# A change to a kernel

A Trainium2 kernel in raw Bass. Each change is traced through the code before it is run; then its result is given, and at the end why.

## The inputs

From the reference program:

~~~python
kernel_name = 'mk_hybrid_d1_jaxref_r8_ac3e63'
~~~

The reference program's inputs, by name, type and shape:

~~~text
L0_attn_a_x: float32 [16, 512, 128]
L0_attn_a_qkv_w: float32 [128, 384]
L0_attn_a_qkv_b: float32 [384]
L0_attn_a_out_w: float32 [128, 128]
L0_attn_a_out_b: float32 [128]
L0_attn_b_qkv_w: float32 [128, 384]
L0_attn_b_qkv_b: float32 [384]
L0_attn_b_out_w: float32 [128, 128]
L0_attn_b_out_b: float32 [128]
L0_ffn_ln_gamma: float32 [128]
L0_ffn_ln_beta: float32 [128]
L0_ffn_fc1_q: int32 [128, 512]
L0_ffn_fc1_scales: float32 [1, 512]
L0_ffn_fc1_bias: float32 [512]
L0_ffn_fc2_q: int32 [512, 128]
L0_ffn_fc2_scales: float32 [4, 128]
L0_ffn_fc2_bias: float32 [128]
~~~

## The kernel

This version passes the check below. Parts that the changes do not touch are left out, as marked.

~~~python
from contextlib import ExitStack
import concourse.bass as bass
from concourse import mybir
from concourse.alu_op_type import AluOpType as ALU
F32 = mybir.dt.float32
BF16 = mybir.dt.bfloat16
I32 = mybir.dt.int32
ACT = mybir.ActivationFunctionType
AX_X = mybir.AxisListType.X
P = 128
BATCH, TOK, D = 16, 512, 128
HEADS, HD = 16, 8
FF = 512
LAYERS = 2
ITEMS = LAYERS * BATCH
R = TOK // P
QUADS = 4
FC = FF // P
UNITS = HEADS * R
SLOTS = QUADS * R
QK_ROWS = 8
MAX_ROW = 7
VCOLS = 32
SCALE = HD ** -0.5
EPS = 1e-5
RING = 3
HALVES_SWAPPED = [p ^ (HD // 2) for p in range(32)]
PBUF = 4
def per_row(bias):
    return bias.rearrange("u (o n) -> u o n", o=1).to_broadcast([P, R, D])
def wait_past(eng, sem, value):
    if not isinstance(value, int) or value > 0:
        eng.wait_ge(sem, value)
def pass_alone(eng, passed):
    eng.sem_inc(passed, 1)
def ring_before(i):
    return i - RING if i >= RING else [63, 61, 62][i] - UNITS
def stages(T):
    return dict(ln=0 <= T + 3 < ITEMS, proj=0 <= T + 2 < ITEMS, mx=0 <= T + 1 < ITEMS,
                attn=0 <= T < ITEMS, out=0 <= T - 1 < ITEMS, ffn=0 <= T - 2 < ITEMS, next_ln=0 <= T + 4 < ITEMS, first_proj=T + 2 == 0)
STEADY = dict(ln=True, proj=True, mx=True, attn=True, out=True, ffn=True, next_ln=True, first_proj=False)
HT_SLOT, XT_SLOT, FC1_SLOTS, QK_SLOTS, OUT_SLOT, FC2_SLOTS, V_SLOT = 1, 0, [2, 5, 6, 8], [3, 4], 9, [10, 11], 15
MAXT_SLOTS = [13, 13, 14, 7]
O_SLOTS = [5, 9, 13, 1]
PART_SLOTS = [(0, 0, 7), (1, 0, 9), (1, 1, 10)]
Q_PART2_SLOT = 8
LOOP_FROM, LOOP_TO = 4, 28
FIRST, LAST = -3, ITEMS + 1
def run_bodies(eng, body, before={}):
    for T in range(FIRST, LOOP_FROM):
        if T in before:
            before[T]()
        body(T, T % 2, stages(T))
    with eng.Fori(LOOP_FROM // 2, LOOP_TO // 2) as u:
        body(2 * u, 0, STEADY)
        body(2 * u + 1, 1, STEADY)
    for T in range(LOOP_TO, LAST + 1):
        body(T, T % 2, stages(T))
def hybrid_layers(nc, x, w_attn, b_qk, b_v, b_out, gamma, beta, fc1_q, fc1_s, fc1_b, fc2_q, fc2_s, fc2_b,
                  cos_t, sin_t, ident_t, out):
    with ExitStack() as ctx:
        def sb(name, shape, dt=F32):
            return ctx.enter_context(nc.sbuf_tensor(name, shape, dt))
        def ps(name, shape, dt=F32):
            return ctx.enter_context(nc.psum_tensor(name, shape, dt))
        def sem(name):
            return ctx.enter_context(nc.semaphore(name))
        hidden = nc.dram_tensor("hidden", (BATCH, P, R * D), F32, kind="Internal").ap()
        qk_dram = nc.dram_tensor("qk_dram", (2, P, QK_ROWS, TOK), BF16, kind="Internal").ap()
        o_dram = nc.dram_tensor("o_dram", (QUADS, 4, VCOLS, TOK), F32, kind="Internal").ap()
        l_dram = nc.dram_tensor("l_dram", (P, TOK // HD), F32, kind="Internal").ap()
        ident = sb("ident", [P, P])
        ident_bf = sb("ident_bf", [P, P], BF16)
# ... lines 74 to 87 left out
        w1 = sb("w1", [P, FF])
        w2 = sb("w2", [P, FC, D])
        fc1_bias = sb("fc1_bias", [P, FC])
        fc1_bias_half = sb("fc1_bias_half", [P, FC])
# ... lines 92 to 95 left out
        x_in = sb("x_in", [P, R, D])
        xn = sb("xn", [P, R, D])
# ... lines 98 to 105 left out
        q_stack = [sb(f"q_stack{i}", [P, HEADS // 2, TOK], BF16) for i in range(2)]
        k_stack = [sb(f"k_stack{i}", [P, HEADS // 2, TOK], BF16) for i in range(2)]
        v_sb = [sb(f"v_sb{i}", [P, R, HEADS, VCOLS]) for i in range(2)]
        neg_max = sb("neg_max", [P, QUADS, R, 2, 2])
        max_parts = sb("max_parts", [P, 2, R, 2, 3, 2], BF16)
        max_rest = sb("max_rest", [P, R, 2, 2])
        max_rows = sb("max_rows", [12, 2, TOK], BF16)
        probs = sb("probs", [P, PBUF, 4, TOK])
        o_sb = sb("o_sb", [P, 2, TOK])
        l_sb = sb("l_sb", [P, TOK // HD])
        l_inv = sb("l_inv", [P, TOK // HD])
        l_bc = sb("l_bc", [P, TOK])
        attn_raw = sb("attn_raw", [P, TOK])
# ... lines 119 to 124 left out
        hT = sb("hT", [P, TOK])
        fc1_y = sb("fc1_y", [P, 2, TOK])
        fc1_t = sb("fc1_t", [P, 2, TOK])
# ... lines 128 to 131 left out
        LN_IN, LN_A, LN_B = range(3)
        stats = sb("stats", [P, 3, R, 6])
        mean_var = sb("mean_var", [P, 3, R, 2])
        var_eps = sb("var_eps", [P, 3, R])
        rstd = sb("rstd", [P, 3, R])
        s_bank = [ps(f"s_bank{i}", [P, TOK]) for i in range(RING)]
        t_bank = [ps(f"t_bank{i}", [P, TOK]) for i in range(RING)]
        o_bank = ps("o_bank", [P, TOK])
        misc = ps("misc", [P, TOK])
        misc_bf = misc[:, 0:TOK // 2].bitcast(BF16)
        tables_loaded = sem("tables_loaded")
        const_loaded = sem("const_loaded")
        fill_ready = sem("fill_ready")
        fill_written = sem("fill_written")
        dve_setup = sem("dve_setup")
        pool_setup = sem("pool_setup")
# ... lines 148 to 172 left out
        s_max = sem("s_max")
        max_split = sem("max_split")
        maxT_ready = sem("maxT_ready")
        maxT_copied = sem("maxT_copied")
        max_rows_loaded = [sem(f"max_rows_loaded{g}") for g in range(QUADS)]
# ... lines 178 to 190 left out
        out_ready = sem("out_ready")
        x1_done = sem("x1_done")
        hT_ready = sem("hT_ready")
        hT_copied = sem("hT_copied")
        fc1_ready = sem("fc1_ready")
        fc1_copied = sem("fc1_copied")
        silu_done = sem("silu_done")
        x2_base_done = sem("x2_base_done")
        fc2_ready = sem("fc2_ready")
        x2_done = sem("x2_done")
        stored = sem("stored")
        sp_passed = sem("sp_passed")
        dve_passed = sem("dve_passed")
# ... lines 204 to 206 left out
        def rotate(eng, side, b):
            n = 4 * b + 2 * side
            eng.wait_ge(lin_copied, 2 * b + side + 1)
            wait_past(eng, rope_sum, 2 * b + side)
            eng.tensor_tensor(rope_a[:, :], lin[side][:, :], cos_sb[:, :], ALU.mult).then_inc(rope_done, 1)
            eng.wait_ge(swap_done, 2 * b + side + 1)
            eng.tensor_tensor(rope_b[:, :], swapped[side][:, :], sin_sb[:, :], ALU.mult).then_inc(rope_done, 1)
            eng.wait_ge(rope_done, n + 2)
            wait_past(eng, part_rest, 4 * (b - 1) + 2 * side + 1)
            eng.tensor_tensor(rotated[side][:, :], rope_a[:, :], rope_b[:, :], ALU.add).then_inc(rope_sum, 1)
        def part_subtract(eng, side, n, b):
            if side == 0 and n == 1:
                eng.wait_ge(q_part2_copied, b + 1)
            else:
                eng.wait_ge(part_copied, 3 * b + side + n + 1)
            if n == 0:
                eng.tensor_tensor(rest[side][:, :], rotated[side][:, :], parts[side][:, 0, :],
                                  ALU.subtract).then_inc(part_rest, 1)
            else:
                eng.tensor_tensor(parts[side][:, 2, :], rest[side][:, :], parts[side][:, 1, :],
                                  ALU.subtract).then_inc(part_rest, 1)
        @block.sync
        def _(sp):
            def load_qk_weights(layer):
                sp.dma_start(w_qk[:, :, :], w_attn[layer, :, 0:2, :]).then_inc(qk_w_loaded, 16)
                sp.dma_start(qk_bias[:, :], b_qk[layer]).then_inc(qk_w_loaded, 16)
            def load_v_weights(layer):
                sp.dma_start(w_v[:, :], w_attn[layer, :, 2, :]).then_inc(v_w_loaded, 16)
                sp.dma_start(v_bias[:, :, :], per_row(b_v[layer:layer + 1])).then_inc(v_w_loaded, 16)
            def load_out_weights(layer):
                sp.dma_start(w_out[:, :], w_attn[layer, :, 3, :]).then_inc(out_w_loaded, 16)
                sp.dma_start(out_bias[:, :, :], per_row(b_out[layer:layer + 1])).then_inc(out_w_loaded, 16)
            def rows_of(b, layer):
                return x[b] if layer == 0 else hidden[b - BATCH]
            def max_rows_in(b, par, g):
                sp.wait_ge(maxT_copied, 4 * b + g + 1)
                for s in range(2):
                    sp.dma_start(q_stack[par][64 * s + MAX_ROW:64 * s + MAX_ROW + 3 * HD:HD, 2 * g:2 * g + 2, :],
                                 max_rows[6 * s:6 * s + 6, g % 2, :]).then_inc(max_rows_loaded[g], 16)
            def o_out(b, g):
                if g == 0:
                    wait_past(sp, l_loaded, 16 * b)
                    wait_past(sp, o_loaded, 16 * b)
                sp.wait_ge(o_copied, 4 * b + g + 1)
                sp.dma_start(o_dram[g].rearrange("j c n -> (j c) n"), o_sb[:, g % 2, :]).then_inc(o_written[g % 2], 16)
            def stack_in(b, par, g):
                wait_past(sp, t_ready, UNITS * (b - 2) + 16 * (g + 1))
                for side, dst in ((0, q_stack[par]), (1, k_stack[par])):
                    src = qk_dram[side].rearrange("(p s d) t n -> p (s d t) n", s=2, d=HD)
                    sp.dma_start(dst[:, 2 * g:2 * g + 2, :],
                                 src[2 * g:2 * g + 2].rearrange("p r n -> r p n")).then_inc(stack_loaded[g], 16)
            def body(T, par, on, in_layer=0, res_layer=0, store_layer=0, reload_qk=False, reload_v=False,
# ... lines 259 to 271 left out
                if on["out"]:
# ... lines 273 to 277 left out
                    wait_past(sp, l_inverted, b)
                    sp.dma_start(l_sb[:, :], o_dram[:, :, HD, :].rearrange("g j (a n) -> (g j) a n", a=HD)).then_inc(l_loaded, 16)
                    wait_past(sp, attn_scaled, b)
                    sp.dma_start(attn_raw[:, :], o_dram[:, :, 0:HD, :].rearrange("g j d n -> (g j) d n")).then_inc(o_loaded, 16)
                if on["attn"]:
                    wait_past(sp, x_biased_done, T)
                    if res_layer:
                        sp.wait_ge(stored, 16 * (T - BATCH + 1))
                    pass_alone(sp, sp_passed)
                    sp.dma_start(x_res[:, :, :].rearrange("p r d -> p (r d)"), rows_of(T, res_layer)).then_inc(x_res_loaded, 16)
                if on["out"]:
                    b = T - 1
                    sp.wait_ge(l_inverted, b + 1)
                    wait_past(sp, l_bc_loaded, 16 * b)
                    sp.dma_start(l_dram, l_inv[:, :]).then_inc(l_written, 16)
                    sp.wait_ge(l_written, 16 * (b + 1))
                    sp.dma_start(l_bc[:, :], l_dram.rearrange("(h a) (o n) -> h o (a n)", a=HD, o=1)
                                 .to_broadcast([HEADS, HD, TOK])).then_inc(l_bc_loaded, 16)
                if on["attn"]:
                    o_out(T, 0)
                    max_rows_in(T, par, 3)
                if on["proj"]:
                    b = T + 2
                    for g in range(QUADS):
                        wait_past(sp, stack_loaded[g], 32 * b)
                    sp.wait_ge(part_rest, 4 * b + 2)
                    qp, kp = parts
# ... lines 305 to 314 left out
                if on["ffn"]:
                    b = T - 2
                    sp.wait_ge(x2_done, b + 1)
                    pass_alone(sp, sp_passed)
                    dst = hidden[b] if store_layer == 0 else out[b - BATCH]
                    sp.dma_start(dst, x2[:, :, :].rearrange("p r d -> p (r d)")).then_inc(stored, 16)
                if on["mx"]:
                    max_rows_in(T + 1, 1 - par, 0)
                if on["proj"]:
                    b = T + 2
                    sp.wait_ge(parts_written, 96 * (b + 1))
                    stack_in(b, par, 0)
                    stack_in(b, par, 1)
                if on["mx"]:
                    max_rows_in(T + 1, 1 - par, 1)
                if on["attn"]:
                    o_out(T, 2)
                if on["mx"]:
                    max_rows_in(T + 1, 1 - par, 2)
                if on["attn"]:
                    if reload_out:
                        sp.wait_ge(out_ready, BATCH)
                        sp.wait_ge(x_biased_done, BATCH)
                        load_out_weights(1)
                        sp.wait_ge(out_w_loaded, 64)
                    sp.sem_inc(out_w_ok, 1)
                if on["next_ln"]:
                    b = T + 4
                    wait_past(sp, ln_norm[LN_IN], b)
                    if in_layer:
                        sp.wait_ge(stored, 16 * (b - BATCH + 1))
                    pass_alone(sp, sp_passed)
                    sp.dma_start(x_in[:, :, :].rearrange("p r d -> p (r d)"), rows_of(b, in_layer)).then_inc(x_in_loaded, 16)
                if on["proj"]:
                    stack_in(T + 2, par, 2)
                    stack_in(T + 2, par, 3)
            def single(T):
                body(T, T % 2, stages(T), in_layer=int(T + 4 >= BATCH), res_layer=int(T >= BATCH),
                     store_layer=int(T - 2 >= BATCH), reload_qk=T + 2 == BATCH, reload_v=T + 1 == BATCH, reload_out=T == BATCH)
            sp.dma_start(x_in[:, :, :].rearrange("p r d -> p (r d)"), rows_of(0, 0)).then_inc(x_in_loaded, 16)
            load_qk_weights(0)
            for dst, src in ((ident, ident_t), (cos_sb, cos_t), (sin_sb, sin_t)):
                sp.dma_start(dst[:, :], src).then_inc(tables_loaded, 16)
            sp.wait_ge(fill_ready, 2)
            for s in range(2):
                sp.dma_start(qk_dram[s, :, MAX_ROW, :], fill[:, s, :]).then_inc(fill_written, 16)
            load_v_weights(0)
            load_out_weights(0)
            sp.wait_ge(qk_w_loaded, 32)
            sp.wait_ge(v_w_loaded, 32)
            sp.wait_ge(out_w_loaded, 32)
            sp.wait_ge(fill_written, 32)
            for T in range(FIRST, LOOP_FROM):
                single(T)
            with sp.Fori(LOOP_FROM // 2, 6) as u:
                body(2 * u, 0, STEADY)
                body(2 * u + 1, 1, STEADY)
            for T in range(12, BATCH + 2):
                single(T)
# ... lines 374 to 376 left out
            for T in range(LOOP_TO, LAST + 1):
                single(T)
            sp.wait_ge(stored, 16 * ITEMS)
        @block.tensor
        def _(pe):
            last_misc = [None]
            def misc_free():
                if last_misc[0] is not None:
                    wait_past(pe, *last_misc[0])
            def body(T, par, on):
                def score_max_pair(g, qt, a):
                    b = T + 1
                    if qt == 0 and a == 0:
                        pe.wait_ge(stack_loaded[g], 32 * (b + 1))
                    for s in range(2):
                        i = 16 * g + 4 * qt + 2 * a + s
                        wait_past(pe, s_max, UNITS * b + ring_before(i) + 1)
                        rows = slice(64 * s, 64 * s + 64)
                        nc.tensor.matmul(s_bank[i % RING][:, :], q_stack[1 - par][rows, 2 * g + a, qt * P:(qt + 1) * P],
                                         k_stack[1 - par][rows, 2 * g + a, :], start=True, stop=True).then_inc(s_ready, 1)
                def score_exp_pair(g, kc, a):
                    b = T
                    if kc == 0 and a == 0:
                        pe.wait_ge(max_rows_loaded[g], 32 * (b + 1))
                    for s in range(2):
                        i = 16 * g + 4 * kc + 2 * a + s
                        wait_past(pe, exp_done, UNITS * b + ring_before(i) + 1)
                        rows = slice(64 * s, 64 * s + 64)
                        nc.tensor.matmul(t_bank[i % RING][:, :], k_stack[par][rows, 2 * g + a, kc * P:(kc + 1) * P],
                                         q_stack[par][rows, 2 * g + a, :], start=True, stop=True).then_inc(t_ready, 1)
                def weighted_sum(b, vpar, k):
                    g, kc = divmod(k, R)
                    if k == 0:
                        pe.wait_ge(v_done, b + 1)
                    if kc == 0:
                        wait_past(pe, o_copied, 4 * b + g)
                    pe.wait_ge(exp_done, UNITS * b + 4 * (k + 1))
                    for j in range(4):
                        mm = nc.tensor.matmul(o_bank[32 * j:32 * j + 32, :], v_sb[vpar][:, kc, 4 * g + j, :],
                                              probs[:, k % PBUF, j, :], start=kc == 0, stop=kc == R - 1)
                    mm.then_inc(pv_done, 1)
                def transpose_rows(src, b, normed, ready, copied):
                    pe.wait_ge(normed, b + 1)
                    misc_free()
                    for r in range(R):
                        mm = nc.tensor.transpose(misc[:, r * P:(r + 1) * P], src[:, r, :], ident[:, :])
                    mm.then_inc(ready, 1)
                    last_misc[0] = (copied, b + 1)
                def project_qk(n):
                    b = T + 2
                    if n == 0:
                        pe.wait_ge(qk_w_ok, b + 1)
                        pe.wait_ge(xT_copied, b + 1)
                    misc_free()
                    nc.tensor.matmul(misc[:, :], w_qk[:, n, :], xnT[par][:, :], start=True, stop=True).then_inc(qk_ready, 1)
                    last_misc[0] = (lin_copied, 2 * b + n + 1)
                def project_v():
                    b = T + 1
                    pe.wait_ge(v_w_ok, b + 1)
                    misc_free()
                    for r in range(R):
                        mm = nc.tensor.matmul(misc[:, r * P:(r + 1) * P], xnT[1 - par][:, r * P:(r + 1) * P], w_v[:, :],
                                              start=True, stop=True)
                    mm.then_inc(v_ready, 1)
                    last_misc[0] = (v_done, b + 1)
                def max_to_rows(b, g):
                    pe.wait_ge(max_split, 16 * b + 4 * g + 4)
                    misc_free()
                    for r in range(R):
                        mm = nc.tensor.transpose(misc_bf[0:12, r * P:(r + 1) * P],
                                                 max_parts[:, g % 2, r, :, :, :].rearrange("p s n a -> p (s n a)"), ident_bf[:, :])
                    mm.then_inc(maxT_ready, 1)
                    last_misc[0] = (maxT_copied, 4 * b + g + 1)
                def project_out():
                    b = T - 1
                    pe.wait_ge(attn_scaled, b + 1)
                    pe.wait_ge(out_w_ok, b + 1)
                    misc_free()
                    for r in range(R):
                        mm = nc.tensor.matmul(misc[:, r * P:(r + 1) * P], attnT[:, r * P:(r + 1) * P], w_out[:, :],
                                              start=True, stop=True)
                    mm.then_inc(out_ready, 1)
                    last_misc[0] = (x1_done, b + 1)
                def fc1(c):
                    b = T - 2
                    if c == 0:
                        pe.wait_ge(hT_copied, b + 1)
                    misc_free()
                    nc.tensor.matmul(misc[:, :], w1[:, c * P:(c + 1) * P], hT[:, :], start=True, stop=True).then_inc(fc1_ready, 1)
                    last_misc[0] = (fc1_copied, 4 * b + c + 1)
                def fc2(r):
                    b = T - 2
                    if r == 0:
                        pe.wait_ge(silu_done, 4 * (b + 1))
                        misc_free()
                    for c in range(FC):
                        mm = nc.tensor.matmul(misc[:, r * P:(r + 1) * P], act_sb[:, c, r * P:(r + 1) * P], w2[:, c, :],
                                              start=c == 0, stop=c == FC - 1)
                    if r == R - 1:
                        mm.then_inc(fc2_ready, 1)
                        last_misc[0] = (x2_done, b + 1)
                if not isinstance(T, int) or T == LOOP_TO:
                    last_misc[0] = (v_done, T + 1)
                for k in range(SLOTS):
# ... lines 481 to 493 left out
                    if k == OUT_SLOT and on["out"]:
                        project_out()
                    if k in FC2_SLOTS and on["ffn"]:
                        fc2(2 * FC2_SLOTS.index(k))
                    if k == V_SLOT and on["mx"]:
                        project_v()
                    if k == MAXT_SLOTS[3] and on["attn"]:
                        max_to_rows(T, 3)
                    if k == MAXT_SLOTS[0] and on["mx"]:
                        max_to_rows(T + 1, 0)
                    if k == MAXT_SLOTS[2] and on["mx"]:
                        max_to_rows(T + 1, 2)
                    if on["attn"]:
                        score_exp_pair(g, n, 1)
                    if on["mx"]:
                        score_max_pair(g, n, 1)
                    if k == MAXT_SLOTS[1] and on["mx"]:
                        max_to_rows(T + 1, 1)
                    if k in FC2_SLOTS and on["ffn"]:
                        fc2(2 * FC2_SLOTS.index(k) + 1)
                    if k == 0 and on["out"]:
                        weighted_sum(T - 1, 1 - par, SLOTS - 1)
                    if k > 0 and on["attn"]:
                        weighted_sum(T, par, k - 1)
            run_bodies(pe, body, {FIRST + 1: lambda: pe.wait_ge(tables_loaded, 16 * n_tables),
                                  FIRST + 2: lambda: pe.wait_ge(dve_setup, 4)})
        @block.scalar
        def _(act):
# ... lines 522 to 526 left out
            ):
                act.dma_start(dst, src).then_inc(const_loaded, 16)
            def body(T, par, on):
                def exps(k, a):
                    if a == 0:
                        wait_past(act, pv_done, 16 * T + k + 1 - PBUF)
                    for s in range(2):
                        i = 4 * k + 2 * a + s
                        act.wait_ge(t_ready, UNITS * T + i + 1)
                        nc.scalar.activation(probs[:, k % PBUF, 2 * a + s, :], t_bank[i % RING][:, :], ACT.Exp,
                                             scale=SCALE).then_inc(exp_done, 1)
                def max_rows_copy(b, g):
                    act.wait_ge(maxT_ready, 4 * b + g + 1)
                    wait_past(act, max_rows_loaded[(g + 2) % 4], 32 * (b + g // 2))
                    nc.scalar.copy(max_rows[:, g % 2, :], misc_bf[0:12, :]).then_inc(maxT_copied, 1)
                def o_copy(b, g):
                    act.wait_ge(pv_done, 16 * b + 4 * (g + 1))
                    wait_past(act, o_written[g % 2], 32 * b + 16 * (g // 2))
                    nc.scalar.copy(o_sb[:, g % 2, :], o_bank[:, :]).then_inc(o_copied, 1)
                def part_copy(side, n):
                    b = T + 2
                    if side == 0 and n == 0:
                        wait_past(act, parts_written, 96 * b)
                    if n == 0:
                        act.wait_ge(rope_sum, 2 * b + side + 1)
                    else:
                        act.wait_ge(part_rest, 4 * b + 3)
                    src = rotated[side] if n == 0 else rest[side]
                    nc.scalar.copy(parts[side][:, n, :], src[:, :]).then_inc(part_copied, 1)
                def add_bias(side):
                    b = T + 2
                    act.wait_ge(qk_ready, 2 * b + side + 1)
                    wait_past(act, rope_done, 4 * (b - 1) + 2 * side + 2)
                    nc.scalar.activation(lin[side][:, :], misc[:, :], ACT.Identity,
                                         bias=qk_bias[:, side:side + 1]).then_inc(lin_copied, 1)
                def silu_terms(c):
                    b = T - 2
                    act.wait_ge(fc1_ready, 4 * b + c + 1)
                    wait_past(act, silu_done, 4 * b + c - 1)
                    nc.scalar.activation(fc1_y[:, c % 2, :], misc[:, :], ACT.Identity, bias=fc1_bias[:, c:c + 1])
                    nc.scalar.activation(fc1_t[:, c % 2, :], misc[:, :], ACT.Tanh, bias=fc1_bias_half[:, c:c + 1],
                                         scale=0.5).then_inc(fc1_copied, 1)
                for k in range(SLOTS):
                    if on["attn"]:
                        exps(k, 0)
                    if k == O_SLOTS[3] and on["out"]:
                        o_copy(T - 1, 3)
# ... lines 574 to 577 left out
                    if k == XT_SLOT and on["proj"]:
                        b = T + 2
                        act.wait_ge(xT_ready, b + 1)
                        wait_past(act, v_ready, b - 1)
                        nc.scalar.copy(xnT[par][:, :], misc[:, :]).then_inc(xT_copied, 1)
                    if k in QK_SLOTS and on["proj"]:
                        add_bias(QK_SLOTS.index(k))
                    if k == HT_SLOT and on["ffn"]:
                        b = T - 2
                        act.wait_ge(hT_ready, b + 1)
                        wait_past(act, fc1_ready, 4 * b)
                        nc.scalar.activation(hT[:, :], misc[:, :], ACT.Identity, bias=beta_sb[:, 0:1],
                                             scale=gamma_sb[:, 0:1]).then_inc(hT_copied, 1)
                    if k == MAXT_SLOTS[3] and on["attn"]:
                        max_rows_copy(T, 3)
                    if k == MAXT_SLOTS[0] and on["mx"]:
                        max_rows_copy(T + 1, 0)
                    if k == MAXT_SLOTS[2] and on["mx"]:
                        max_rows_copy(T + 1, 2)
                    for side, n, slot in PART_SLOTS:
                        if k == slot and on["proj"]:
                            part_copy(side, n)
                    if on["attn"]:
                        exps(k, 1)
                    if k == MAXT_SLOTS[1] and on["mx"]:
                        max_rows_copy(T + 1, 1)
            run_bodies(act, body, {FIRST + 2: lambda: act.wait_ge(dve_setup, 4)})
        @block.vector
        def _(dve):
            nc.vector.memset(fill[:, 0, :], 0.0).then_inc(fill_ready, 1)
            nc.vector.memset(fill[:, 1, :], 1.0).then_inc(fill_ready, 1)
            def prepare():
                dve.wait_ge(pool_setup, 5)
# ... lines 611 to 613 left out
                nc.vector.scalar_tensor_tensor(out=w1[:, :], in0=q1_int[:, :], scalar=-128.0, in1=s1[:, :],
                                               op0=ALU.add, op1=ALU.mult).then_inc(dve_setup, 1)
                nc.vector.scalar_tensor_tensor(out=w2[:, :, :], in0=q2_int[:, :, :], scalar=-128.0, in1=s2[:, :, :],
                                               op0=ALU.add, op1=ALU.mult).then_inc(dve_setup, 1)
                dve.wait_ge(dve_setup, 2)
                nc.vector.tensor_scalar(w2[:, :, :], w2[:, :, :], 0.25, None, ALU.mult).then_inc(dve_setup, 1)
                nc.vector.tensor_scalar(fc1_bias_half[:, :], fc1_bias[:, :], 0.5, None, ALU.mult)
                nc.vector.tensor_scalar(fc2_bias_half[:, :, :], fc2_bias_in[:, :, :], 0.5, None, ALU.mult).then_inc(dve_setup, 1)
            def layer_norm_stats(which, src, b):
                for r in range(R):
                    st = nc.vector.bn_stats(stats[:, which, r, :], src[:, r, :])
                st.then_inc(ln_stat[which], 1)
            def layer_norm_variance(which, b):
                dve.wait_ge(ln_stat[which], 3 * b + 1)
                pass_alone(dve, dve_passed)
                for r in range(R):
                    ag = nc.vector.bn_aggr(mean_var[:, which, r, :], stats[:, which, r, :])
                ag.then_inc(ln_stat[which], 1)
                dve.wait_ge(ln_stat[which], 3 * b + 2)
                nc.vector.tensor_scalar(var_eps[:, which, :], mean_var[:, which, :, 1], EPS, None, ALU.add)\
                    .then_inc(ln_stat[which], 1)
            def layer_norm_apply(which, dst, src, b):
                dve.wait_ge(ln_rstd[which], b + 1)
                for r in range(R):
                    nm = nc.vector.tensor_scalar(dst[:, r, :], src[:, r, :], mean_var[:, which, r, 0:1],
                                                 rstd[:, which, r:r + 1], ALU.subtract, ALU.mult)
                nm.then_inc(ln_norm[which], 1)
            def body(T, par, on):
                def maxima(k, a):
                    b = T + 1
                    g, qt = divmod(k, R)
                    if qt == 0 and a == 0:
                        wait_past(dve, max_split, 16 * (b - 1) + 4 * g + 2)
                    for s in range(2):
                        i = 4 * k + 2 * a + s
                        dve.wait_ge(s_ready, UNITS * b + i + 1)
                        nc.vector.tensor_reduce(neg_max[:, g, qt, s, a:a + 1], s_bank[i % RING][:, :], AX_X, ALU.max,
                                                negate=True).then_inc(s_max, 1)
                def swap_halves(side):
                    b = T + 2
                    wait_past(dve, rope_done, 4 * (b - 1) + 2 * side + 2)
                    dve.wait_ge(lin_copied, 2 * b + side + 1)
                    pass_alone(dve, dve_passed)
                    nc.vector.stream_shuffle(swapped[side][:, :], lin[side][:, :], HALVES_SWAPPED).then_inc(swap_done, 1)
                def silu(c):
                    b = T - 2
                    dve.wait_ge(fc1_copied, 4 * b + c + 1)
                    if c == 0:
                        wait_past(dve, fc2_ready, b)
                    nc.vector.scalar_tensor_tensor(out=act_sb[:, c, :], in0=fc1_t[:, c % 2, :], scalar=1.0,
                                                   in1=fc1_y[:, c % 2, :], op0=ALU.add, op1=ALU.mult).then_inc(silu_done, 1)
                for k in range(SLOTS):
                    if on["mx"]:
# ... lines 667 to 669 left out
                        layer_norm_apply(LN_B, hn, h0, T - 2)
                    if k == 1 and on["ln"]:
                        dve.wait_ge(x_in_loaded, 16 * (T + 4))
                        layer_norm_stats(LN_IN, x_in, T + 3)
                    if k == 2 and on["ln"]:
                        layer_norm_variance(LN_IN, T + 3)
                    if k - 1 in QK_SLOTS and on["proj"]:
                        swap_halves(QK_SLOTS.index(k - 1))
                        if on["first_proj"]:
                            rotate(dve, QK_SLOTS.index(k - 1), 0)
                    if k == 4 and on["out"]:
                        b = T - 1
                        dve.wait_ge(l_loaded, 16 * (b + 1))
                        wait_past(dve, l_written, 16 * b)
                        nc.vector.reciprocal(l_inv[:, :], l_sb[:, :]).then_inc(l_inverted, 1)
                    if k - 1 in FC1_SLOTS and on["ffn"]:
                        silu(FC1_SLOTS.index(k - 1))
                    if k == Q_PART2_SLOT and on["first_proj"]:
                        part_subtract(dve, 0, 0, 0)
                    if k == Q_PART2_SLOT and on["proj"]:
                        b = T + 2
                        dve.wait_ge(part_rest, 4 * b + 1)
                        wait_past(dve, parts_written, 96 * b)
                        nc.vector.tensor_copy(parts[0][:, 1, :], rest[0][:, :]).then_inc(q_part2_copied, 1)
                    if k == Q_PART2_SLOT and on["first_proj"]:
                        part_subtract(dve, 0, 1, 0)
# ... lines 696 to 722 left out
                    if k == V_SLOT and on["mx"]:
# ... lines 724 to 726 left out
                        nc.vector.tensor_tensor(v_sb[1 - par][:, :, :, 0:HD].rearrange("p r h d -> p (r h) d"),
                                                misc[:, :].rearrange("p (m d) -> p m d", d=HD),
                                                v_bias[:, :, :].rearrange("p r (h d) -> p (r h) d", d=HD),
                                                ALU.add).then_inc(v_done, 1)
                    if on["mx"]:
                        maxima(k, 1)
            run_bodies(dve, body, {FIRST + 2: prepare})
        @block.gpsimd
        def _(pool):
            nc.gpsimd.memset(neg_half[:, :], -0.5).then_inc(pool_setup, 1)
            pool.wait_ge(pool_setup, 1)
            def fix_v_columns():
                for i in range(2):
                    nc.gpsimd.memset(v_sb[i][:, :, :, :], 0.0).then_inc(pool_setup, 1)
                pool.wait_ge(pool_setup, 3)
                for i in range(2):
                    nc.gpsimd.memset(v_sb[i][:, :, :, HD:HD + 1], 1.0).then_inc(pool_setup, 1)
                pool.wait_ge(tables_loaded, 16 * n_tables)
            def inverse_deviation(which, b):
                pool.wait_ge(ln_stat[which], 3 * (b + 1))
                nc.gpsimd.tensor_tensor(rstd[:, which, :], var_eps[:, which, :], neg_half[:, :], ALU.pow)\
                    .then_inc(ln_rstd[which], 1)
            def split_max(b, g):
                n = 16 * b + 4 * g
                pool.wait_ge(s_max, UNITS * b + 16 * (g + 1))
                wait_past(pool, maxT_ready, 4 * b + g - 1)
                pass_alone(pool, pool_passed)
                nc.gpsimd.tensor_copy(max_parts[:, g % 2, :, :, 0, :], neg_max[:, g, :, :, :]).then_inc(max_split, 1)
                pool.wait_ge(max_split, n + 1)
                nc.gpsimd.tensor_tensor(max_rest[:, :, :, :], neg_max[:, g, :, :, :], max_parts[:, g % 2, :, :, 0, :],
                                        ALU.subtract).then_inc(max_split, 1)
                pool.wait_ge(max_split, n + 2)
                pass_alone(pool, pool_passed)
                nc.gpsimd.tensor_copy(max_parts[:, g % 2, :, :, 1, :], max_rest[:, :, :, :]).then_inc(max_split, 1)
                pool.wait_ge(max_split, n + 3)
                nc.gpsimd.tensor_tensor(max_parts[:, g % 2, :, :, 2, :], max_rest[:, :, :, :], max_parts[:, g % 2, :, :, 1, :],
                                        ALU.subtract).then_inc(max_split, 1)
            def flat(t):
                return t[:, :, :].rearrange("p r d -> p (r d)")
            def body(T, par, on):
                if on["attn"]:
                    split_max(T, 3)
                if on["out"]:
                    b = T - 1
                    pool.wait_ge(x_res_loaded, 16 * (b + 1))
                    pool.wait_ge(out_w_ok, b + 1)
                    wait_past(pool, x1_done, b)
                    nc.gpsimd.tensor_tensor(flat(x_biased), flat(x_res), flat(out_bias), ALU.add).then_inc(x_biased_done, 1)
                if on["ln"]:
                    b = T + 3
                    inverse_deviation(LN_IN, b)
                    wait_past(pool, xT_ready, b)
                    pool.wait_ge(ln_rstd[LN_IN], b + 1)
                    pass_alone(pool, pool_passed)
                    for r in range(R):
                        nm = nc.gpsimd.tensor_scalar(xn[:, r, :], x_in[:, r, :], mean_var[:, LN_IN, r, 0:1],
                                                     rstd[:, LN_IN, r:r + 1], ALU.subtract, ALU.mult)
                    nm.then_inc(ln_norm[LN_IN], 1)
                if on["mx"]:
                    split_max(T + 1, 0)
                if on["proj"] and not on["first_proj"]:
                    rotate(pool, 0, T + 2)
                    rotate(pool, 1, T + 2)
                if on["out"]:
                    b = T - 1
                    pool.wait_ge(o_loaded, 16 * (b + 1))
                    pool.wait_ge(l_bc_loaded, 16 * (b + 1))
                    wait_past(pool, out_ready, b)
                    nc.gpsimd.tensor_tensor(attnT[:, :], attn_raw[:, :], l_bc[:, :], ALU.mult).then_inc(attn_scaled, 1)
                if on["proj"] and not on["first_proj"]:
                    part_subtract(pool, 0, 0, T + 2)
                if on["mx"]:
                    split_max(T + 1, 1)
                if on["proj"] and not on["first_proj"]:
                    part_subtract(pool, 0, 1, T + 2)
                    part_subtract(pool, 1, 0, T + 2)
                if on["out"]:
                    inverse_deviation(LN_A, T - 1)
                if on["proj"] and not on["first_proj"]:
                    part_subtract(pool, 1, 1, T + 2)
                if on["out"]:
                    b = T - 1
                    pool.wait_ge(ln_norm[LN_A], b + 1)
                    nc.gpsimd.tensor_tensor(flat(x1_h0), flat(x1), flat(h0), ALU.add).then_inc(x2_base_done, 1)
                    pool.wait_ge(x2_base_done, 2 * b + 1)
                    wait_past(pool, x2_done, b)
                    nc.gpsimd.tensor_tensor(flat(x2_base), flat(x1_h0), flat(fc2_bias_half), ALU.add).then_inc(x2_base_done, 1)
                if on["mx"]:
                    split_max(T + 1, 2)
                if on["out"]:
                    inverse_deviation(LN_B, T - 1)
            run_bodies(pool, body, {FIRST + 1: fix_v_columns,
                                    FIRST + 2: lambda: pool.wait_ge(dve_setup, 4)})
def kernel(**inputs):
# ... lines 821 to 838 left out
    cos_t = np.tile(np.concatenate([cos, cos]), (HEADS, 1)).astype(np.float32)
    sin_t = np.tile(np.concatenate([-sin, sin]), (HEADS, 1)).astype(np.float32)
# ... lines 841 to 852 left out
    args = [nc.dram_tensor(n, v.shape, mybir.dt.from_np(v.dtype), kind="ExternalInput").ap() for n, v in arrays.items()]
    args.append(nc.dram_tensor("out_0", (BATCH, P, R * D), F32, kind="ExternalOutput").ap())
# ... lines 855 to 859 left out
~~~

## The check

Each version is built for the chip and then run in the instruction-level simulator with its race detector on. The run must end, and the outputs must be finite and agree with the reference within bounds. A version can fail by a data race, a semaphore race, a deadlock, NaN or inf, wrong values, a read of memory that it has not written, or a refusal by the build. The simulator fills memory that was never written with NaN and refuses most reads of bytes that still belong to an earlier tile.

## Change 1, to the kernel above

~~~diff
--- before.py
+++ after.py
@@ -37,15 +37,16 @@
     return i - RING if i >= RING else [63, 61, 62][i] - UNITS
 def stages(T):
     return dict(ln=0 <= T + 3 < ITEMS, proj=0 <= T + 2 < ITEMS, mx=0 <= T + 1 < ITEMS,
-                attn=0 <= T < ITEMS, out=0 <= T - 1 < ITEMS, ffn=0 <= T - 2 < ITEMS, next_ln=0 <= T + 4 < ITEMS, first_proj=T + 2 == 0)
-STEADY = dict(ln=True, proj=True, mx=True, attn=True, out=True, ffn=True, next_ln=True, first_proj=False)
-HT_SLOT, XT_SLOT, FC1_SLOTS, QK_SLOTS, OUT_SLOT, FC2_SLOTS, V_SLOT = 1, 0, [2, 5, 6, 8], [3, 4], 9, [10, 11], 15
-MAXT_SLOTS = [13, 13, 14, 7]
+                attn=0 <= T < ITEMS, out=0 <= T - 1 < ITEMS, ffn=0 <= T - 2 < ITEMS, next_ln=0 <= T + 4 < ITEMS, first_ln=T + 3 == 0, first_proj=T + 2 == 0)
+STEADY = dict(ln=True, proj=True, mx=True, attn=True, out=True, ffn=True, next_ln=True, first_ln=False, first_proj=False)
+HT_SLOT, XT_SLOT, FC1_SLOTS, QK_SLOTS, OUT_SLOT, FC2_SLOTS, V_SLOT = 1, 0, [5, 6, 7, 8], [3, 4], 9, [10, 11], 15
+MAXT_SLOTS = [13, 2]
 O_SLOTS = [5, 9, 13, 1]
 PART_SLOTS = [(0, 0, 7), (1, 0, 9), (1, 1, 10)]
 Q_PART2_SLOT = 8
 LOOP_FROM, LOOP_TO = 4, 28
 FIRST, LAST = -3, ITEMS + 1
+TAIL = ITEMS - 3
 def run_bodies(eng, body, before={}):
     for T in range(FIRST, LOOP_FROM):
         if T in before:
@@ -109,7 +110,7 @@
         neg_max = sb("neg_max", [P, QUADS, R, 2, 2])
         max_parts = sb("max_parts", [P, 2, R, 2, 3, 2], BF16)
         max_rest = sb("max_rest", [P, R, 2, 2])
-        max_rows = sb("max_rows", [12, 2, TOK], BF16)
+        max_rows = sb("max_rows", [12, 2, 2, TOK], BF16)
         probs = sb("probs", [P, PBUF, 4, TOK])
         o_sb = sb("o_sb", [P, 2, TOK])
         l_sb = sb("l_sb", [P, TOK // HD])
@@ -138,7 +139,7 @@
         t_bank = [ps(f"t_bank{i}", [P, TOK]) for i in range(RING)]
         o_bank = ps("o_bank", [P, TOK])
         misc = ps("misc", [P, TOK])
-        misc_bf = misc[:, 0:TOK // 2].bitcast(BF16)
+        misc_bf = misc[:, :].bitcast(BF16)
         tables_loaded = sem("tables_loaded")
         const_loaded = sem("const_loaded")
         fill_ready = sem("fill_ready")
@@ -194,6 +195,7 @@
         hT_copied = sem("hT_copied")
         fc1_ready = sem("fc1_ready")
         fc1_copied = sem("fc1_copied")
+        y_done = sem("y_done")
         silu_done = sem("silu_done")
         x2_base_done = sem("x2_base_done")
         fc2_ready = sem("fc2_ready")
@@ -238,11 +240,12 @@
                 sp.dma_start(out_bias[:, :, :], per_row(b_out[layer:layer + 1])).then_inc(out_w_loaded, 16)
             def rows_of(b, layer):
                 return x[b] if layer == 0 else hidden[b - BATCH]
-            def max_rows_in(b, par, g):
-                sp.wait_ge(maxT_copied, 4 * b + g + 1)
-                for s in range(2):
-                    sp.dma_start(q_stack[par][64 * s + MAX_ROW:64 * s + MAX_ROW + 3 * HD:HD, 2 * g:2 * g + 2, :],
-                                 max_rows[6 * s:6 * s + 6, g % 2, :]).then_inc(max_rows_loaded[g], 16)
+            def max_rows_in(b, par, pair):
+                sp.wait_ge(maxT_copied, 2 * b + pair + 1)
+                for g in (2 * pair, 2 * pair + 1):
+                    for s in range(2):
+                        sp.dma_start(q_stack[par][64 * s + MAX_ROW:64 * s + MAX_ROW + 3 * HD:HD, 2 * g:2 * g + 2, :],
+                                     max_rows[6 * s:6 * s + 6, pair, g % 2, :]).then_inc(max_rows_loaded[g], 16)
             def o_out(b, g):
                 if g == 0:
                     wait_past(sp, l_loaded, 16 * b)
@@ -285,6 +288,8 @@
                         sp.wait_ge(stored, 16 * (T - BATCH + 1))
                     pass_alone(sp, sp_passed)
                     sp.dma_start(x_res[:, :, :].rearrange("p r d -> p (r d)"), rows_of(T, res_layer)).then_inc(x_res_loaded, 16)
+                if on["attn"]:
+                    max_rows_in(T, par, 1)
                 if on["out"]:
                     b = T - 1
                     sp.wait_ge(l_inverted, b + 1)
@@ -295,7 +300,6 @@
                                  .to_broadcast([HEADS, HD, TOK])).then_inc(l_bc_loaded, 16)
                 if on["attn"]:
                     o_out(T, 0)
-                    max_rows_in(T, par, 3)
                 if on["proj"]:
                     b = T + 2
                     for g in range(QUADS):
@@ -318,19 +322,17 @@
                     pass_alone(sp, sp_passed)
                     dst = hidden[b] if store_layer == 0 else out[b - BATCH]
                     sp.dma_start(dst, x2[:, :, :].rearrange("p r d -> p (r d)")).then_inc(stored, 16)
-                if on["mx"]:
-                    max_rows_in(T + 1, 1 - par, 0)
                 if on["proj"]:
                     b = T + 2
+                    if on["first_proj"]:
+                        sp.wait_ge(fill_written, 32)
                     sp.wait_ge(parts_written, 96 * (b + 1))
                     stack_in(b, par, 0)
                     stack_in(b, par, 1)
-                if on["mx"]:
-                    max_rows_in(T + 1, 1 - par, 1)
                 if on["attn"]:
                     o_out(T, 2)
                 if on["mx"]:
-                    max_rows_in(T + 1, 1 - par, 2)
+                    max_rows_in(T + 1, 1 - par, 0)
                 if on["attn"]:
                     if reload_out:
                         sp.wait_ge(out_ready, BATCH)
@@ -361,10 +363,11 @@
             load_v_weights(0)
             load_out_weights(0)
             sp.wait_ge(qk_w_loaded, 32)
+            single(FIRST)
+            single(FIRST + 1)
             sp.wait_ge(v_w_loaded, 32)
             sp.wait_ge(out_w_loaded, 32)
-            sp.wait_ge(fill_written, 32)
-            for T in range(FIRST, LOOP_FROM):
+            for T in range(FIRST + 2, LOOP_FROM):
                 single(T)
             with sp.Fori(LOOP_FROM // 2, 6) as u:
                 body(2 * u, 0, STEADY)
@@ -439,14 +442,16 @@
                                               start=True, stop=True)
                     mm.then_inc(v_ready, 1)
                     last_misc[0] = (v_done, b + 1)
-                def max_to_rows(b, g):
-                    pe.wait_ge(max_split, 16 * b + 4 * g + 4)
+                def max_to_rows(b, pair):
+                    pe.wait_ge(max_split, 16 * b + 8 * (pair + 1))
                     misc_free()
-                    for r in range(R):
-                        mm = nc.tensor.transpose(misc_bf[0:12, r * P:(r + 1) * P],
-                                                 max_parts[:, g % 2, r, :, :, :].rearrange("p s n a -> p (s n a)"), ident_bf[:, :])
+                    for half in range(2):
+                        for r in range(R):
+                            mm = nc.tensor.transpose(misc_bf[0:12, half * TOK + r * P:half * TOK + (r + 1) * P],
+                                                     max_parts[:, half, r, :, :, :].rearrange("p s n a -> p (s n a)"),
+                                                     ident_bf[:, :])
                     mm.then_inc(maxT_ready, 1)
-                    last_misc[0] = (maxT_copied, 4 * b + g + 1)
+                    last_misc[0] = (maxT_copied, 2 * b + pair + 1)
                 def project_out():
                     b = T - 1
                     pe.wait_ge(attn_scaled, b + 1)
@@ -461,9 +466,16 @@
                     b = T - 2
                     if c == 0:
                         pe.wait_ge(hT_copied, b + 1)
-                    misc_free()
-                    nc.tensor.matmul(misc[:, :], w1[:, c * P:(c + 1) * P], hT[:, :], start=True, stop=True).then_inc(fc1_ready, 1)
-                    last_misc[0] = (fc1_copied, 4 * b + c + 1)
+                    if on["mx"]:
+                        bank = misc
+                        misc_free()
+                        last_misc[0] = (fc1_copied, 4 * b + c + 1)
+                    else:
+                        bank = s_bank[(4 * b + c) % RING]
+                        pe.wait_ge(s_max, UNITS * ITEMS)
+                        pe.wait_ge(fc1_copied, 4 * b + c + 1 - RING)
+                        wait_past(pe, y_done, 4 * (b - TAIL) + c + 1 - RING)
+                    nc.tensor.matmul(bank[:, :], w1[:, c * P:(c + 1) * P], hT[:, :], start=True, stop=True).then_inc(fc1_ready, 1)
                 def fc2(r):
                     b = T - 2
                     if r == 0:
@@ -497,18 +509,14 @@
                         fc2(2 * FC2_SLOTS.index(k))
                     if k == V_SLOT and on["mx"]:
                         project_v()
-                    if k == MAXT_SLOTS[3] and on["attn"]:
-                        max_to_rows(T, 3)
+                    if k == MAXT_SLOTS[1] and on["attn"]:
+                        max_to_rows(T, 1)
                     if k == MAXT_SLOTS[0] and on["mx"]:
                         max_to_rows(T + 1, 0)
-                    if k == MAXT_SLOTS[2] and on["mx"]:
-                        max_to_rows(T + 1, 2)
                     if on["attn"]:
                         score_exp_pair(g, n, 1)
                     if on["mx"]:
                         score_max_pair(g, n, 1)
-                    if k == MAXT_SLOTS[1] and on["mx"]:
-                        max_to_rows(T + 1, 1)
                     if k in FC2_SLOTS and on["ffn"]:
                         fc2(2 * FC2_SLOTS.index(k) + 1)
                     if k == 0 and on["out"]:
@@ -535,10 +543,12 @@
                         act.wait_ge(t_ready, UNITS * T + i + 1)
                         nc.scalar.activation(probs[:, k % PBUF, 2 * a + s, :], t_bank[i % RING][:, :], ACT.Exp,
                                              scale=SCALE).then_inc(exp_done, 1)
-                def max_rows_copy(b, g):
-                    act.wait_ge(maxT_ready, 4 * b + g + 1)
-                    wait_past(act, max_rows_loaded[(g + 2) % 4], 32 * (b + g // 2))
-                    nc.scalar.copy(max_rows[:, g % 2, :], misc_bf[0:12, :]).then_inc(maxT_copied, 1)
+                def max_rows_copy(b, pair):
+                    act.wait_ge(maxT_ready, 2 * b + pair + 1)
+                    for g in (2 * pair, 2 * pair + 1):
+                        wait_past(act, max_rows_loaded[g], 32 * b)
+                    nc.scalar.copy(max_rows[:, pair, :, :].rearrange("p g t -> p (g t)"), misc_bf[0:12, :])\
+                        .then_inc(maxT_copied, 1)
                 def o_copy(b, g):
                     act.wait_ge(pv_done, 16 * b + 4 * (g + 1))
                     wait_past(act, o_written[g % 2], 32 * b + 16 * (g // 2))
@@ -563,8 +573,12 @@
                     b = T - 2
                     act.wait_ge(fc1_ready, 4 * b + c + 1)
                     wait_past(act, silu_done, 4 * b + c - 1)
-                    nc.scalar.activation(fc1_y[:, c % 2, :], misc[:, :], ACT.Identity, bias=fc1_bias[:, c:c + 1])
-                    nc.scalar.activation(fc1_t[:, c % 2, :], misc[:, :], ACT.Tanh, bias=fc1_bias_half[:, c:c + 1],
+                    if on["mx"]:
+                        bank = misc
+                        nc.scalar.activation(fc1_y[:, c % 2, :], bank[:, :], ACT.Identity, bias=fc1_bias[:, c:c + 1])
+                    else:
+                        bank = s_bank[(4 * b + c) % RING]
+                    nc.scalar.activation(fc1_t[:, c % 2, :], bank[:, :], ACT.Tanh, bias=fc1_bias_half[:, c:c + 1],
                                          scale=0.5).then_inc(fc1_copied, 1)
                 for k in range(SLOTS):
                     if on["attn"]:
@@ -588,19 +602,15 @@
                         wait_past(act, fc1_ready, 4 * b)
                         nc.scalar.activation(hT[:, :], misc[:, :], ACT.Identity, bias=beta_sb[:, 0:1],
                                              scale=gamma_sb[:, 0:1]).then_inc(hT_copied, 1)
-                    if k == MAXT_SLOTS[3] and on["attn"]:
-                        max_rows_copy(T, 3)
+                    if k == MAXT_SLOTS[1] and on["attn"]:
+                        max_rows_copy(T, 1)
                     if k == MAXT_SLOTS[0] and on["mx"]:
                         max_rows_copy(T + 1, 0)
-                    if k == MAXT_SLOTS[2] and on["mx"]:
-                        max_rows_copy(T + 1, 2)
                     for side, n, slot in PART_SLOTS:
                         if k == slot and on["proj"]:
                             part_copy(side, n)
                     if on["attn"]:
                         exps(k, 1)
-                    if k == MAXT_SLOTS[1] and on["mx"]:
-                        max_rows_copy(T + 1, 1)
             run_bodies(act, body, {FIRST + 2: lambda: act.wait_ge(dve_setup, 4)})
         @block.vector
         def _(dve):
@@ -657,6 +667,13 @@
                     nc.vector.stream_shuffle(swapped[side][:, :], lin[side][:, :], HALVES_SWAPPED).then_inc(swap_done, 1)
                 def silu(c):
                     b = T - 2
+                    if not on["mx"]:
+                        n = 4 * (b - TAIL) + c
+                        dve.wait_ge(fc1_ready, 4 * b + c + 1)
+                        dve.wait_ge(silu_done, 4 * b + c - 1)
+                        nc.vector.tensor_scalar(fc1_y[:, c % 2, :], s_bank[(4 * b + c) % RING][:, :], fc1_bias[:, c:c + 1],
+                                                None, ALU.add).then_inc(y_done, 1)
+                        dve.wait_ge(y_done, n + 1)
                     dve.wait_ge(fc1_copied, 4 * b + c + 1)
                     if c == 0:
                         wait_past(dve, fc2_ready, b)
@@ -673,6 +690,8 @@
                         layer_norm_stats(LN_IN, x_in, T + 3)
                     if k == 2 and on["ln"]:
                         layer_norm_variance(LN_IN, T + 3)
+                        if on["first_ln"]:
+                            layer_norm_apply(LN_IN, xn, x_in, 0)
                     if k - 1 in QK_SLOTS and on["proj"]:
                         swap_halves(QK_SLOTS.index(k - 1))
                         if on["first_proj"]:
@@ -749,7 +768,7 @@
             def split_max(b, g):
                 n = 16 * b + 4 * g
                 pool.wait_ge(s_max, UNITS * b + 16 * (g + 1))
-                wait_past(pool, maxT_ready, 4 * b + g - 1)
+                wait_past(pool, maxT_ready, 2 * b + g // 2)
                 pass_alone(pool, pool_passed)
                 nc.gpsimd.tensor_copy(max_parts[:, g % 2, :, :, 0, :], neg_max[:, g, :, :, :]).then_inc(max_split, 1)
                 pool.wait_ge(max_split, n + 1)
@@ -775,6 +794,7 @@
                 if on["ln"]:
                     b = T + 3
                     inverse_deviation(LN_IN, b)
+                if on["ln"] and not on["first_ln"]:
                     wait_past(pool, xT_ready, b)
                     pool.wait_ge(ln_rstd[LN_IN], b + 1)
                     pass_alone(pool, pool_passed)
~~~

### Trace

1. The diff in order.
   - `stages`/`STEADY` gain `first_ln`. FC1 slots become 5, 6, 7, 8, `MAXT_SLOTS` becomes `[13, 2]`, and `TAIL` = 29.
   - `max_rows` doubles to `[12, 2, 2, TOK]`, and `misc_bf` spans the whole bank. `y_done` is new.
   - SP: `max_rows_in` works per pair and moves. The `fill_written` wait moves, and two `single` calls precede the v/out weight waits.
   - PE: `max_to_rows` makes eight transposes per pair. `fc1` uses `s_bank` when `mx` is off.
   - ACT: `max_rows_copy` works per pair. The tail `silu_terms` drops Identity.
   - DVE: the tail `silu` adds a `tensor_scalar` from `s_bank`, and the first LN is applied on DVE.
   - Pool: `split_max` has a new wait, and the first LN apply is skipped.

2. Are the `maxT_ready` counts right? Item b gives pair 0 value 2b+1 and pair 1 value 2b+2. `split_max` for g=0,1 waits 2b, the previous item's pair 1. For g=2,3 it waits 2b+1, this item's pair 0. Both reads of `max_parts[:, g % 2]` are therefore finished. With b=0 and g=0 the wait is skipped, and with b=31 and g=3 it is 63. PE waits for `max_split` 16b+8 or 16b+16, so both halves are written. The counts close.

3. Does `max_rows` get overwritten too early? It is indexed by pair; `max_rows_copy` waits for `max_rows_loaded[g]` at 32b for both groups, and each item adds two DMAs of 16. At b=5 that is 160, exactly five items. The bf16 output has 1024 elements of 2 bytes, 2048 bytes, one bank; source and destination are both 12 by 1024. Storage grows 2 KiB per partition, and the total cannot be formed from the printed lines.

4. May rows 7, 15 and 23 of `q_stack` be replaced while a max score still reads them? `maxT_copied` for a pair follows `max_split`, which follows `s_max` for all units of both groups. Each `score_max_pair` matmul has then completed. `score_exp_pair` at g=2 starts in slot 8 and waits for `max_rows_loaded[2]`; pair 1 is copied in slot 2. That dependency holds.

5. Could the new slots deadlock?
   - At T, PE slot 2 needs `max_split` 16T+16 from `split_max(T, 3)` at the top of Pool's body. That needs `s_max` 64(T+1), finished by the earlier slot 15, and `maxT_ready` 2T+1 from slot 13 of T-1. Pool's preceding `split_max(T, 2)` needs the same slot 13.
   - SP waits for `maxT_copied` 2T+2 before `l_inverted`. ACT slot 2 supplies it without needing that later SP work.
   - `fc1(2)` in slot 7 waits for ACT's copy from slot 6. ACT's `silu_terms(2)` waits for `silu_done` 4b+1 from DVE slot 6, which needs `fc1_copied` from slot 5. The exact ACT call lies in omitted lines; no printed wait closes a cycle.

6. Does moving `fill_written` expose unwritten DRAM? At T=-2, `first_proj` is true and SP executes `sp.wait_ge(fill_written, 32)` before the first `stack_in`. The fill DMAs were issued before `single(FIRST)`. The later `v_w_loaded` and `out_w_loaded` waits come before T=-1, when `mx` first enables `project_v`. The omitted SP lines are not needed for that enabling fact.

7. Is the DVE first LN complete? At T=-3, DVE sets `ln_stat` to 3, Pool writes `rstd` and raises `ln_rstd`, and DVE waits for 1 before reading it. DVE raises `ln_norm` to 1. Pool's next increment at T=-2 waits for `xT_ready` 1, behind PE's `normed` wait of 1. Neither increment can substitute for the other. The `x_in` reload also waits for `ln_norm` 1. Removing Pool's apply removes its `ln_rstd` wait with it, while DVE has its own.

8. Where does the tail begin? `mx` is true through T=30. The tail bodies are T=31, 32, 33 with b=29, 30, 31. The first index is 4*29=116, bank 2, and c=3 reuses bank 2 after `fc1_copied` 117 and `y_done` 1. At T=32, c=0 uses bank 0 and waits for `fc1_copied` 118 and `y_done` 2, matching T=31's c=1. The last index is 127, bank 1; it waits for `fc1_copied` 125 and `y_done` 9, exactly index 124's two readers. PE's `s_max` wait of 2048 also closes the old score reads.

9. Are `fc1_y` and `act_sb` correct in the tail? DVE waits for `silu_done` 4b+c-1 before reusing `fc1_y[c % 2]`, then for `y_done` n+1 and `fc1_copied` before combining. Values are complete. `fc1_bias[:, c:c+1]` is a per-partition scalar and DVE may read PSUM with it. `last_misc` is untouched by tail `fc1`, which is right since `misc` is not used.

10. What separates the two readers of one tail bank? ACT runs `act.wait_ge(fc1_ready, 4 * b + c + 1)` and a `silu_done` wait, then reads `bank[:, :]` for Tanh. DVE runs `dve.wait_ge(fc1_ready, 4 * b + c + 1)` and the same `silu_done` threshold, then reads `s_bank[(4 * b + c) % RING][:, :]`. At b=29, c=0 both need `fc1_ready` 117 and `silu_done` 115, and both read bank 2 on all 128 partitions. ACT never waits for `y_done`. DVE waits for `fc1_copied` only after issuing its read. Nothing orders the pair.

11. Is read against read harmless? The Trainium skill's PSUM page says two different engines may not access the same bank and quadrant at once; it measures ScalarE-read with VectorE-read raising `PSUM_COLLISION`, with wrong data for colliding readers. Before the change ACT alone read each FC1 result, so its two activations were serial. The new DVE read makes the collision possible for all twelve tail matmuls. Data dependencies protect PE's later overwrite, but not these two reads from each other.

12. Weighing: the max-pair protocol, tail ring and first-item paths close on printed waits. The sole open fault is the unordered ACT/DVE access to `s_bank`, first possible at T=31 with index 116. The forecast is a PSUM bank conflict; the residual doubt is whether the detector counts two reads.

Verdict before the run: it fails with a data race (chance of passing: 42 in 100).

### Result

The version failed with a data race.

~~~text
PsumBankConflict: PSUM bank conflict (core 0): DVE READ(s_bank2) and the earlier Activation READ(s_bank2) both use PSUM bank 2, partitions 0-31, and nothing orders them: the earlier instruction is Activation instruction #2658 and engine DVE is only synchronized with Activation instructions through #2653.
Prior Instruction I-12369 : ACT Activation wait:S[silu_done]>=115 out=[dt.float32@fc1_t_set:[[1024, 128], [1, 512]]] in=[dt.float32@s_bank2_set:[[512, 128], [1, 512]], dt.float32@fc1_bias_half_set:[[4, 128], [1, 1]], 0.5, 0] func=ActivationFunctionType.Tanh  update:S[fc1_copied]++1
Current Instruction I-16047 : DVE TensorScalarPtr wait:S[silu_done]>=115 out=[dt.float32@fc1_y_set:[[1024, 128], [1, 512]]] in=[dt.float32@s_bank2_set:[[512, 128], [1, 512]], dt.float32@fc1_bias_set:[[4, 128], [1, 1]]] op0=AluOpType.add reverse0=False op1=AluOpType.bypass reverse1=False apply_transpose=False is_tensor_scalar_addr=False is_scalar_tensor_tensor=False is_tensor_tensor_scan=False negate_second_output=False  update:S[y_done]++1
~~~

## Trying a fix

Step 10 found it: the message's ACT Tanh and DVE `tensor_scalar`, both with `silu_done` at 115, are b=29, c=0 on `s_bank2`; DVE is synchronized through Activation #2653, not #2658. DVE needs `fc1_copied` 117 before its read; already awaited later, it is the cheapest edge for all twelve pairs.

~~~diff
--- before.py
+++ after.py
@@ -671,4 +671,5 @@
                         n = 4 * (b - TAIL) + c
                         dve.wait_ge(fc1_ready, 4 * b + c + 1)
+                        dve.wait_ge(fc1_copied, 4 * b + c + 1)
                         dve.wait_ge(silu_done, 4 * b + c - 1)
                         nc.vector.tensor_scalar(fc1_y[:, c % 2, :], s_bank[(4 * b + c) % RING][:, :], fc1_bias[:, c:c + 1],
~~~

Tanh raises `fc1_copied` on completion, so each DVE bank read now follows the ACT read of that bank. The reverse order at reuse is held by PE, whose matmul waits for `y_done` of the index three earlier. No cycle arises: ACT needs only `fc1_ready` and `silu_done` 4b+c-1, from an earlier combination, and DVE already waited for this count. No storage is added. The remaining risk is a later fault that this conflict hid in the last three bodies. Chance of passing: 90 in 100.

The patched version passed the check.

The run confirms that ordering DVE's read behind the Tanh passes for all twelve tail matmuls; the patched version was not run on a chip. It cures the fault and keeps the DVE add. It gives up the overlap of the two engines on one bank, which is the overlap at fault. In the tail, DVE's `fc1_ready` wait and its second `fc1_copied` wait are now redundant. An ACT wait on `y_done` before the Tanh is the other place for the edge; it was not tried.

## Why change 1 failed

The rule is that two engines must not use one PSUM bank and quadrant at once, read against read included; it stands in the simulator's message and in the Trainium skill's PSUM page. Before the change, ACT's own queue kept both reads of an FC1 result apart. That page's measurement is of ScalarE and VectorE reads on trn2, so a chip is exposed whenever the two reads of the failing version overlap (not run).

The trace in hindsight. The forecast was right. Step 10 decided it and step 11 supplied the rule; the numbers of step 10 recount correctly.

Step 5 rested partly on a left-out ACT call and said so.

The failing run settles the doubt in step 12: the checker does count two reads. The patched version keeps the pair transposes, the new slots, the first LN on DVE and the tail ring with its `y_done` waits, so the doubts about steps 2 to 9 are settled for the simulator only. The passing run showed no second fault behind the conflict.

To carry over. When a change puts an access to a PSUM bank on another engine, look for a wait that orders it with every other engine's access, read or write, to the same bank and quadrant. A shared wait on the producer puts each reader after the producer, but does not order the readers with each other.
